# A change to a kernel

A Trainium2 kernel in raw Bass. Each change is traced through the code before it is run; then its result is given, and at the end why.

## The inputs

From the reference program:

~~~python
kernel_name = 'mk_flamingo_gated_d1_seqx_r2_8cf811'
~~~

The reference program's inputs, by name, type and shape:

~~~text
x: float32 [2, 2048, 512]
ctx_1024: float32 [2, 77, 512]
mask_BxS_ff1: float32 [2, 2048]
mask_BxS2_ik0: int32 [2, 77]
g_xattn: float32 [1]
g_ffn: float32 [1]
L0_xattn_Ws: float32 [512, 512]
L0_xattn_W: float32 [512, 512]
L0_xattn_w: float32 [512, 1]
L0_xattn_b: float32 [1, 512]
L0_xattn_Wcw: float32 [1, 512]
L0_xattn_bcw: float32 [1]
L0_xattn_Wcb: float32 [1, 512]
L0_xattn_bcb: float32 [1]
L0_ffn_clip_x: float32 [1]
L0_ffn_clip_down: float32 [1]
L0_ffn_w_gate: float32 [1408, 512]
L0_ffn_w_up: float32 [1408, 512]
L0_ffn_w_down: float32 [512, 1408]
~~~

## The kernel

This version passes the check below. Parts that the changes do not touch are left out, as marked.

~~~python
import concourse.bass as bass
from concourse import mybir
from contextlib import ExitStack
def flamingo_gated_block(nc, x, ctx_in, q_mask, g_xattn, g_ffn, Ws, W, w, b, Wcw, bcw, Wcb, bcb,
                         clip_x, clip_down, w_gate, w_up, w_down, out, h_spill):
    f32 = mybir.dt.float32
    bf16 = mybir.dt.bfloat16
    i32 = mybir.dt.int32
    ALU = mybir.AluOpType
    ACT = mybir.ActivationFunctionType
    AX = mybir.AxisListType.X
    B, S, D = x.shape
    T = ctx_in.shape[1]
    I = w_gate.shape[0]
    P = 128
    TILES = B * S // P
    BT = S // P
    EC = D // P
    IC = I // P
    RB = B * S // 512
    BTL = 4
    SLOTS = 6
    SPILLED = RB - SLOTS
    NEG = -1e30
    PAD = -3e38
    EPS = 1e-5
    QMAX = 127.0
    MAGIC = 12582912.0
    PIECES = B * EC * T
    PER_B = EC * T
    UNIT, NSLOT = 3, 3
    RING = UNIT * NSLOT
    NUNIT = -(-PIECES // UNIT)
    EARLY = 2 * UNIT
    KG = -(-T // 32)
    Q4 = 4
    assert S == Q4 * 512 and B == 2 and D == Q4 * P and T <= 32 * KG
    x_rows = x.rearrange("b s d -> (b s) d")
    out_rows = out.rearrange("b s d -> (b s) d")
    x_tiles = x_rows.rearrange("(t p) d -> p t d", p=P)
    stack = ExitStack()
    with stack:
        def sb(name, shape, dt=f32):
            return stack.enter_context(nc.sbuf_tensor(name, shape, dt))
        def sem(name):
            return stack.enter_context(nc.semaphore(name))
        big = sb("big", [P, SLOTS * IC * 512])
        h_slots = big[:, :].rearrange("p (s i r) -> p s i r", s=SLOTS, i=IC)
        R0 = RING * S
        ring = big[:, 0:R0].rearrange("p (s c) -> p s c", s=RING)
        F0 = R0 + EC * S
        xnT = big[:, R0:F0].rearrange("p (k c) -> p k c", k=EC)
        Z0 = F0 + 2 * S
        feat = big[:, F0:Z0].rearrange("p (s c) -> p s c", s=2)
        rho_sb = big[:, Z0:Z0 + KG * 512].rearrange("p (k c) -> p k c", k=KG)
        e_sb = big[:, Z0 + KG * 512:Z0 + 2 * KG * 512].rearrange("p (c n) -> p c n", c=Q4)
        ws_sb = big[:, Z0:Z0 + EC * D].rearrange("p (k e) -> p k e", k=EC)
        txt = big[0:T, Z0 + EC * D:Z0 + EC * D + B * D].rearrange("p (b d) -> p b d", b=B)
        wgu = sb("wgu", [P, EC * 2 * I], bf16)
        wgu8 = wgu[:, :].rearrange("p (j i) -> p j i", j=EC * 2)
        hq = wgu[:, :].rearrange("p (s i r) -> p s i r", s=2, i=IC)
        wd = sb("wd", [P, IC, D], bf16)
        early = wgu[:, :].bitcast(f32)
        late = wd[:, :, :].rearrange("p i d -> p (i d)").bitcast(f32)
        FIT = EC * I // D
        def x_first(i):
            return early[:, i * D:(i + 1) * D] if i < FIT else late[:, (i - FIT) * D:(i - FIT + 1) * D]
        aux = sb("aux", [P, 7680])
        w_sb = aux[:, 0:2048].rearrange("p (k e) -> p k e", k=EC)
        xs = aux[:, 2048:4096].rearrange("p (s c) -> p s c", s=4)
        wstage = aux[:, 4096:4096 + I]
        wq_sb = aux[:, 5504:5504 + I // 2].bitcast(bf16)
        txtT = aux[:, 4096:4096 + EC * B * T].rearrange("p (k n) -> p k n", k=EC)
        wcb_bc = aux[:, 4736:4736 + 2 * EC * P].rearrange("p (c k m) -> p c k m", c=2, k=EC)
        prod = aux[:, 6272:6272 + 2 * Q4 * KG * 32].rearrange("p (c t n) -> p c t n", c=2, t=Q4)
        sd_bc = aux[:, 4096:4608].rearrange("p (k c) -> p k c", k=EC)
        xqT = aux[:, 0:2048].bitcast(bf16).rearrange("p (s k r) -> p s k r", s=2, k=EC)
        xt = aux[:, 2048:3584].rearrange("p (s c) -> p s c", s=3)
        xu = aux[:, 3584:4608].rearrange("p (s c) -> p s c", s=2)
        x1 = aux[:, 3584:5632].rearrange("p (s c) -> p s c", s=4)
        sg = aux[:, 4608:5632].rearrange("p (s c) -> p s c", s=2)
        xq = aux[:, 5632:6144].bitcast(bf16).rearrange("p (s c) -> p s c", s=2)
        y = aux[:, 5632:7168].rearrange("p (s c) -> p s c", s=3)
        scol = aux[:, 7168:7680]
        ident = sb("ident", [P, P])
        identb = sb("identb", [P, P], bf16)
        bcast = sb("bcast", [P, P])
        atxt = sb("atxt", [P, EC, B * T])
        crow = sb("crow", [P, 2, B, KG * 32])
        wslide = sb("wslide", [P, EC, 63])
        rows16 = sb("rows16", [4 * EC, P])
        cols16 = sb("cols16", [P, 4, EC])
        wcol, bcol, cwcol = cols16[:, 0, :], cols16[:, 1, :], cols16[:, 2:4, :]
        scal = sb("scal", [P, 6])
        tg = sb("tg", [P, 2])
        sig = sb("sig", [P, 2])
        silu_warm = sb("silu_warm", [P, 2])
        maski = sb("maski", [P, KG, B], i32)
        negm = sb("negm", [P, KG, B])
        bn = sb("bn", [P, TILES, 6])
        mean = sb("mean", [P, TILES])
        var = sb("var", [P, TILES])
        rstd = sb("rstd", [P, TILES])
        ta = sb("ta", [P, TILES])
        tb = sb("tb", [P, TILES])
        mxn = sb("mxn", [P, TILES])
        mstd = sb("mstd", [P, TILES])
        smx = sb("smx", [P, Q4, Q4])
        block_sums = sb("block_sums", [P, 3, Q4])
        soft = sb("soft", [P, 3, TILES])
        num, den = soft[:, 0:2, :], soft[:, 2, :]
        gate_ws = sb("gate_ws", [P, 2, TILES])
        resA = sb("resA", [P, TILES])
        resB = sb("resB", [P, TILES])
        alpha = sb("alpha", [P, TILES])
        beta = sb("beta", [P, TILES])
        gmax = sb("gmax", [P, 4])
        wsc = sb("wsc", [P, 4])
        sgu = sb("sgu", [P, IC, 2])
        sgux = sb("sgux", [P, IC, 2])
        sd = sb("sd", [P, EC])
        hm = sb("hm", [P, RB * IC])
        ps = stack.enter_context(nc.psum_tensor("ps", [P, 8 * 512], f32))
        def bank(k):
            return ps[:, k * 512:(k + 1) * 512]
        def bankb(k):
            return bank(k).bitcast(bf16)
        TB, FB, WB, AB, SOFTB = (3, 4), (5, 6), (7, 4), (2, 0, 1, 7), (3, 4, 5, 6)
        y_ready = sem("y_ready")
        out_stored = [sem(f"out_stored{k}") for k in range(3)]
        x_in = [sem(f"x_in{k}") for k in range(BT // 2)]
        xs_in = [sem(f"xs_in{k}") for k in range(4)]
        w_in = [sem(f"w_in{k}") for k in range(2)]
        ws_in = [sem(f"ws_in{k}") for k in range(2)]
        text_in = sem("text_in")
        wq_ready = sem("wq_ready")
        wt_in = sem("wt_in")
        alpha_ready = sem("alpha_ready")
        xu_ready = sem("xu_ready")
        xt_in = [sem(f"xt_in{k}") for k in range(3)]
        h_ready = sem("h_ready")
        h_stored = [sem(f"h_stored{k}") for k in range(SPILLED)]
        x1_ready = sem("x1_ready")
        hq_low = sem("hq_low")
        hq_ready = sem("hq_ready")
        h_loaded = [sem(f"h_loaded{k}") for k in range(SPILLED)]
        cols_in = sem("cols_in")
        cols_transposed = sem("cols_transposed")
        cols_ready = sem("cols_ready")
        pool_step = sem("pool_step")
        consts_ready = sem("consts_ready")
        wslide_ready = sem("wslide_ready")
        scal_in = sem("scal_in")
        mask_in = sem("mask_in")
        scored = sem("scored")
        y_scaled = sem("y_scaled")
        gates_ready = sem("gates_ready")
        xn_transposed = sem("xn_transposed")
        projected = sem("projected")
        xnT_ready = sem("xnT_ready")
        feat_ready = sem("feat_ready")
        max_ready = sem("max_ready")
        sums_ready = sem("sums_ready")
        tanh_done = sem("tanh_done")
# ... lines 165 to 169 left out
        xq_transposed = sem("xq_transposed")
        up_done = sem("up_done")
        xqT_ready = sem("xqT_ready")
        gate_done = sem("gate_done")
        silu_done = sem("silu_done")
        hscale_ready = sem("hscale_ready")
        hu_ready = sem("hu_ready")
        dve_step = sem("dve_step")
        dve_chain = sem("dve_chain")
# ... lines 179 to 201 left out
        block = stack.enter_context(nc.Block())
        order2 = list(range(SPILLED, RB)) + list(range(SPILLED))
        slot2 = [rb % SLOTS for rb in range(SPILLED, RB)] + [SPILLED % SLOTS + k for k in range(SPILLED)]
        cuts = ((0, 3), (3, 6), (6, 9), (9, IC))
        NC = len(cuts)
        LAG = RING + 1
        MAX0_AT = {8 + 2 * i: i for i in range(BT)}
        STATS_AT = {84 + 4 * i: i for i in range(BT)}
        CHAIN_AT = 150
        NORM_AT = {172 + 7 * i: i for i in range(BT)}
        MAX1_AT = {at + 2: i for at, i in NORM_AT.items()}
        COPY_AT = {at + LAG: i for at, i in NORM_AT.items()}
        FEAT_AT = {}
# ... lines 215 to 219 left out
        FEAT_COPY_AT = {at + LAG: f for at, f in FEAT_AT.items()}
        JOBS = [("gu", i) for i in range(IC)] + [("d", i) for i in range(EC)]
        NJOB = len(JOBS)
        QUANT_AT = dict(zip((50, 64, 80, 96, 112, 128, 200, 220, 262, 365, 378, 400, 445, 475, 522), range(NJOB)))
        WT_AT = {at + 1: j for at, j in QUANT_AT.items()}
        WCOPY_AT = {at + 1 + LAG: j for at, j in QUANT_AT.items()}
        WT_BYTES = [16 if kind == "d" else 32 for kind, _ in JOBS]
        RHO_AT = PER_B + RING
        SHIFT_AT = {PER_B + 14 + UNIT * c: c for c in range(Q4)}
        EXP_AFTER = {at // UNIT + 2: c for at, c in SHIFT_AT.items()}
        SUMS_AT = {at + 24: c for at, c in SHIFT_AT.items()}
        MSTD_AT, SD_AT = 530, 545
        def store_out(sp, n):
            rb, j = order2[n // 4], n % 4
            sp.wait_ge(y_ready, n + 1)
            sp.dma_start(out_rows[(4 * rb + j) * P:(4 * rb + j + 1) * P, :], y[:, n % 3, :])\
              .then_inc(out_stored[n % 3], 16)
        @block.sync
        def _(sp):
            def x_pair(g):
                for i in (2 * g, 2 * g + 1):
                    sp.dma_start(x_first(i), x_rows[i * P:(i + 1) * P, :]).then_inc(x_in[g], 16)
            def text_weights(part, cols):
                sp.dma_start(ws_sb[:, :, cols], Ws.rearrange("(k p) e -> p k e", p=P)[:, :, cols]).then_inc(ws_in[part], 16)
            def feat_weights(part, cols):
                sp.dma_start(w_sb[:, :, cols], W.rearrange("(k p) e -> p k e", p=P)[:, :, cols]).then_inc(w_in[part], 16)
# ... lines 246 to 251 left out
            x_pair(1)
            text_weights(0, slice(0, P))
            feat_weights(0, slice(0, P))
            for g in range(2, BT // 2):
                x_pair(g)
            text_weights(1, slice(P, D))
            feat_weights(1, slice(P, D))
            def x_again(n):
                i = n % BT
                sp.dma_start(xs[:, i % 4, :], x_rows[(BT + i) * P:(BT + i + 1) * P, :]).then_inc(xs_in[i % 4], 16)
            def weight_in(job):
                kind, row = JOBS[job]
                if kind == "d":
                    sp.dma_start(wstage[:, :], w_down[row * P:(row + 1) * P, :]).then_inc(wt_in, 16)
                else:
                    sp.dma_start(wstage[:, 0:D], w_gate[row * P:(row + 1) * P, :]).then_inc(wt_in, 16)
                    sp.dma_start(wstage[:, D:2 * D], w_up[row * P:(row + 1) * P, :]).then_inc(wt_in, 16)
# ... lines 269 to 278 left out
                    i = MAX1_AT[p]
                    sp.wait_ge(max_ready, i + 1)
                    sp.wait_ge(xn_transposed, BT + i + 1)
                    x_again(i + 4)
                if p in QUANT_AT and QUANT_AT[p] + 1 < NJOB:
                    sp.wait_ge(wq_ready, QUANT_AT[p] + 1)
                    weight_in(QUANT_AT[p] + 1)
            sp.wait_ge(max_ready, BT)
            sp.wait_ge(xn_transposed, TILES)
            for n in range(TILES):
                if n >= 3:
                    sp.wait_ge(xu_ready, n - 2)
                sp.dma_start(xt[:, n % 3, :], x_rows[n * P:(n + 1) * P, :]).then_inc(xt_in[n % 3], 16)
                r, c = n // 4 - 2, n % 4
                if 0 <= r < SPILLED:
                    sp.wait_ge(h_ready, IC * (r + 1))
                    cut = slice(*cuts[c])
                    sp.dma_start(h_spill[r][:, cut, :], h_slots[:, r, cut, :]).then_inc(h_stored[r], 16)
            for n in range(TILES):
                q, j = n // 4, n % 4
                rb = order2[q]
                m = TILES + n
                sp.wait_ge(x1_ready, n - 2) if n >= 3 else sp.wait_ge(xu_ready, TILES - 2 + n)
                sp.dma_start(xt[:, m % 3, :], x_rows[(4 * rb + j) * P:(4 * rb + j + 1) * P, :])\
                  .then_inc(xt_in[m % 3], 16)
                if n >= 2:
                    store_out(sp, n - 2)
                k, c = (q - 1) // 2, 2 * ((q - 1) % 2) + j // 2
                if q >= 1 and k < SPILLED and j % 2 == 0:
                    if c == 0:
                        sp.wait_ge(h_stored[k], 16 * NC)
                    sp.wait_ge(hq_ready, 4 * (k + 1))
                    cut = slice(*cuts[c])
                    sp.dma_start(h_slots[:, slot2[k], cut, :], h_spill[k][:, cut, :]).then_inc(h_loaded[k], 16)
            for n in range(TILES - 2, TILES):
                store_out(sp, n)
            for s in range(3):
                sp.wait_ge(out_stored[s], 16 * len(range(s, TILES, 3)))
        @block.gpsimd
        def _(pool):
            nc.gpsimd.memset(ident[:, :], 0.0).then_inc(pool_step, 1)
            nc.gpsimd.memset(wslide[:, :, :], 0.0).then_inc(pool_step, 1)
            pool.wait_ge(pool_step, 2)
# ... lines 322 to 330 left out
            for part in range(Q4):
                for k in range(KG):
                    n = min(32, T - 32 * k)
                    pool.dma_start(maski[32 * part:32 * part + n, k, :], q_mask[:, 32 * k:32 * k + n].rearrange("b g -> g b"),
                                   allow_slow_non_contiguous=True).then_inc(mask_in, 16)
        @block.scalar
        def _(act):
            def copy_first(i):
                act.wait_ge(xn_transposed, i + 1)
                nc.scalar.activation(xnT[:, :, i * P:(i + 1) * P], bank(TB[i % 2]).rearrange("p (k c) -> p k c", k=EC),
                                     ACT.Identity).then_inc(xnT_ready, 1)
            def copy_feat_first(part):
                act.wait_ge(projected, part + 1)
                nc.scalar.activation(feat[:, 0, part * 512:(part + 1) * 512], bank(FB[part % 2]), ACT.Identity)\
                  .then_inc(feat_ready, 1)
            def early_tanh(part):
                act.wait_ge(feat_ready, part + 1)
                act.wait_ge(atxt_ready, 1)
                cols = slice(part * 512, (part + 1) * 512)
                for t in range(EARLY):
                    last = nc.scalar.activation(ring[:, t, cols], feat[:, 0, cols], ACT.Tanh, bias=atxt[:, 0, t:t + 1])
                    if part == Q4 - 1 and t % UNIT == UNIT - 1:
                        last.then_inc(tanh_done, 1)
# ... lines 354 to 361 left out
            early_tanh(Q4 - 1)
            act.wait_ge(scal_in, 96)
            nc.scalar.activation(tg[:, :], scal[:, 0:2], ACT.Tanh)
            nc.scalar.activation(sig[:, :], scal[:, 2:4], ACT.Exp, scale=-1.0).then_inc(gates_ready, 1)
            def exp_scores(bt, c):
                act.wait_ge(shifted, Q4 * bt + c + 1)
                nc.scalar.activation(e_sb[:, c, :], e_sb[:, c, :], ACT.Exp).then_inc(exp_done, 1)
            for u in range(EARLY // UNIT, NUNIT):
                n = min(UNIT, PIECES - u * UNIT)
                at = UNIT * (u % NSLOT)
                act.wait_ge(sums_ready, u * UNIT + n - EARLY)
                nc.scalar.activation(ring[:, at:at + n, :], ring[:, at:at + n, :], ACT.Tanh).then_inc(tanh_done, 1)
                if u in EXP_AFTER:
                    exp_scores(0, EXP_AFTER[u])
            for c in range(Q4):
                exp_scores(1, c)
            act.wait_ge(soft_done, 1)
            for c in range(2):
                last = nc.scalar.activation(gate_ws[:, c, :], num[:, c, :], ACT.Tanh, bias=scal[:, 4 + c:5 + c])
            last.then_inc(ws_ready, 1)
            act.wait_ge(gates_ready, 1)
            nc.scalar.activation(silu_warm[:, :], tg[:, :], ACT.Silu)
            act.wait_ge(alpha_ready, 1)
            def scale_x(n):
                act.wait_ge(xt_in[n % 3], 16 * (n // 3 + 1))
                if n >= 2:
                    act.wait_ge(xq_ready, n - 1)
                nc.scalar.activation(xu[:, n % 2, :], xt[:, n % 3, :], ACT.Identity, bias=beta[:, n:n + 1],
                                     scale=alpha[:, n:n + 1]).then_inc(xu_ready, 1)
            def copy_xqT(n):
                rb, j = n // 4, n % 4
                act.wait_ge(xq_transposed, n + 1)
                if rb >= 2 and j == 0:
                    act.wait_ge(up_done, IC * (rb - 1))
                nc.scalar.activation(xqT[:, rb % 2, :, j * P:(j + 1) * P],
                                     bankb(6 + n % 2)[:, 0:D].rearrange("p (k c) -> p k c", k=EC),
                                     ACT.Identity).then_inc(xqT_ready, 1)
            scale_x(0)
            for n in range(4):
                if n + 1 < 4:
                    scale_x(n + 1)
                copy_xqT(n)
            for rb in range(RB):
                for i in range(IC):
                    m = rb * IC + i
                    if rb + 1 < RB and i in (0, 2, 4, 6):
                        scale_x(4 * (rb + 1) + i // 2)
                    act.wait_ge(gate_done, m + 1)
                    if m >= 2:
                        act.wait_ge(h_ready, m - 1)
                    nc.scalar.activation(sg[:, m % 2, :], bank(m % 3), ACT.Silu, scale=sgux[:, i, 0:1])\
                      .then_inc(silu_done, 1)
                    if rb + 1 < RB and i in (3, 5, 7, 9):
                        copy_xqT(4 * (rb + 1) + i // 2 - 1)
            act.wait_ge(hscale_ready, 1)
            def scale_h(q, j):
                if q >= SLOTS and j == 0:
                    act.wait_ge(h_loaded[q - SLOTS], 16 * NC)
                part = h_slots[:, slot2[q], :, j * P:(j + 1) * P]
                nc.scalar.activation(part, part, ACT.Copy, scale=gmax[:, 3:4], bias=MAGIC).then_inc(hu_ready, 1)
            def residual(n):
                m = TILES + n
                rb, j = order2[n // 4], n % 4
                g = 4 * rb + j
                act.wait_ge(xt_in[m % 3], 16 * (m // 3 + 1))
                if n >= 4:
                    act.wait_ge(y_ready, n - 3)
                nc.scalar.activation(x1[:, n % 4, :], xt[:, m % 3, :], ACT.Identity, bias=resB[:, g:g + 1],
                                     scale=resA[:, g:g + 1]).then_inc(x1_ready, 1)
            for j in range(4):
                scale_h(0, j)
            for q in range(RB):
                for j in range(4):
                    if q + 1 < RB:
                        scale_h(q + 1, j)
                    residual(4 * q + j)
        @block.vector
        def _(dve):
            steps = [0]
            def link(ins):
                steps[0] += 1
                ins.then_inc(dve_step, 1)
                dve.wait_ge(dve_step, steps[0])
            v = nc.vector
            def move(dst, src):
                return v.tensor_scalar(dst, src, 1.0, None, ALU.mult)
            def chained(lead, ops):
                for k, op in enumerate(ops):
                    if k:
                        dve.wait_ge(dve_chain, lead + k)
                    ins = op()
                    ins.then_inc(dve_chain, 1)
            def rsqrt_ops(o, a, tmp):
                ops = [lambda: v.tensor_scalar(tmp.bitcast(i32), a.bitcast(i32), 1, None, ALU.logical_shift_right),
                       lambda: v.tensor_scalar(o.bitcast(i32), tmp.bitcast(i32), -1.0, float(0x5f3759df),
                                               ALU.mult, ALU.add)]
                for _ in range(3):
                    ops += [lambda: v.tensor_tensor(tmp, o, o, ALU.mult),
                            lambda: v.scalar_tensor_tensor(tmp, tmp, -0.5, a, ALU.mult, ALU.mult),
                            lambda: v.scalar_tensor_tensor(o, tmp, 1.5, o, ALU.add, ALU.mult)]
                return ops
            def mean_rstd_ops(s):
                st, mn, vr, rs, a, c = bn[:, s, :], mean[:, s], var[:, s], rstd[:, s], ta[:, s], tb[:, s]
                return [lambda: v.tensor_tensor(mn, st[:, :, 1], st[:, :, 4], ALU.add),
                        lambda: v.tensor_scalar(mn, mn, 0.5, None, ALU.mult),
                        lambda: v.tensor_tensor(a, st[:, :, 1], st[:, :, 4], ALU.subtract),
                        lambda: v.scalar_tensor_tensor(a, a, 0.25, a, ALU.mult, ALU.mult),
                        lambda: v.tensor_tensor(c, st[:, :, 2], st[:, :, 5], ALU.add),
                        lambda: v.scalar_tensor_tensor(vr, c, 1.0 / D, a, ALU.mult, ALU.add),
                        lambda: v.tensor_scalar(c, vr, EPS, None, ALU.add)] + rsqrt_ops(rs, c, a)
            STAT = 7 + 2 + 3 * 3
            def stats_of(src, i):
                v.bn_stats(bn[:, i, :], src).then_inc(stats_ready, 1)
            def block_stats(first, n, turn):
                dve.wait_ge(stats_ready, first + n)
                chained(STAT * turn, mean_rstd_ops(slice(first, first + n)))
            def normalise(buf, i, turn):
                dve.wait_ge(dve_chain, STAT * (turn + 1))
                v.tensor_scalar(buf, buf, mean[:, i:i + 1], rstd[:, i:i + 1], ALU.subtract, ALU.mult)\
                 .then_inc(xn_ready, 1)
            def row_max(buf, i):
                dve.wait_ge(xn_ready, i + 1)
                return v.tensor_reduce(mxn[:, i:i + 1], buf, AX, ALU.max, apply_absolute_value=True)
            v.memset(negm[:, :, :], PAD)
            dve.wait_ge(cols_transposed, 1)
# ... lines 487 to 492 left out
            def first_stats(g0, g1, turn):
                for g in range(g0, g1):
                    dve.wait_ge(x_in[g], 32)
                    for i in (2 * g, 2 * g + 1):
                        stats_of(x_first(i), i)
                block_stats(2 * g0, 2 * (g1 - g0), turn)
                for i in range(2 * g0, 2 * g1):
                    normalise(x_first(i), i, turn)
            def text_bias(e):
                dve.wait_ge(txt_projected, e + 1)
                v.tensor_scalar(atxt[:, e, :], bank(AB[e])[:, 0:B * T],
                                bcol[:, e:e + 1], None, ALU.add).then_inc(atxt_ready, 1)
            first_stats(0, 2, 0)
            first_stats(2, 4, 1)
# ... lines 507 to 522 left out
            def add_text(p):
                ph, t = p // T, p % T
                bt, e = ph // EC, ph % EC
                if p >= RING:
                    dve.wait_ge(scored, p - RING + 1)
                v.tensor_scalar(ring[:, p % RING, :], feat[:, ph % 2, :], atxt[:, e, bt * T + t:bt * T + t + 1], None,
                                ALU.add).then_inc(sums_ready, 1)
            def copy_xnT(i):
                dve.wait_ge(xn_transposed, BT + i + 1)
                dve.wait_ge(projected, Q4 * EC)
                v.tensor_copy(xnT[:, :, i * P:(i + 1) * P], bank(TB[i % 2]).rearrange("p (k c) -> p k c", k=EC))\
                 .then_inc(xnT_ready, 1)
            def copy_feat(ph, part):
                n = Q4 * ph + part
                dve.wait_ge(projected, n + 1)
                move(feat[:, ph % 2, part * 512:(part + 1) * 512], bank(FB[n % 2])).then_inc(feat_ready, 1)
            def soft_rho(bt):
                dve.wait_ge(scored, PER_B * (bt + 1))
                for k in range(KG):
                    v.tensor_scalar(rho_sb[:, k, :], bank(k), negm[:, k, bt:bt + 1], None, ALU.add).then_inc(rho_copied, 1)
            def by_tile(t):
                return t.rearrange("p (k r g) -> p r k g", k=KG, r=Q4)
            def soft_shift(bt, c):
                n = Q4 * bt + c
                dve.wait_ge(rho_transposed, n + 1)
                scores = by_tile(bank(SOFTB[c])[:, 0:KG * P])
                v.tensor_reduce(smx[:, c, :], scores, mybir.AxisListType.XY, ALU.max).then_inc(smx_ready, 1)
                dve.wait_ge(smx_ready, n + 1)
                v.tensor_tensor(e_sb[:, c, :].rearrange("p (r k g) -> p r k g", r=Q4, k=KG), scores,
                                smx[:, c, :].unsqueeze(2).unsqueeze(3).to_broadcast([P, Q4, KG, 32]),
                                ALU.subtract).then_inc(shifted, 1)
            def soft_sums(bt, c):
                n = Q4 * bt + c
# ... lines 556 to 563 left out
                dve.wait_ge(soft_step, 3 * n + 1)
                v.tensor_reduce(block_sums[:, 0:2, :], prod, AX, ALU.add).then_inc(soft_step, 1)
                dve.wait_ge(soft_step, 3 * n + 2)
                tiles = soft[:, :, BT * bt:BT * (bt + 1)].rearrange("p n (r c) -> p n r c", c=Q4)
                move(tiles[:, :, :, c], block_sums[:, :, :]).then_inc(soft_step, 1)
            def quantise_weights(job):
# ... lines 570 to 574 left out
                dve.wait_ge(wt_in, sum(WT_BYTES[:job + 1]))
                def scaled():
                    for c in range(parts):
                        part = wstage[:, c * step:(c + 1) * step]
                        last = v.tensor_scalar(part, part, wsc[:, 2 + c:3 + c], MAGIC, ALU.mult, ALU.add)
                    return last
# ... lines 581 to 590 left out
                if job:
                    dve.wait_ge(wq_transposed, job)
                v.tensor_scalar(wq_sb[:, 0:width], whole, MAGIC, QMAX, ALU.subtract, ALU.min).then_inc(wq_ready, 1)
                if kind == "d":
                    move(sd[:, row:row + 1], wsc[:, 0:1])
                else:
                    move(sgu[:, row, :], wsc[:, 0:2])
            def copy_weights(job):
                kind, row = JOBS[job]
                cols = slice(row * P, (row + 1) * P)
                dve.wait_ge(wq_transposed, job + 1)
                if kind == "d":
                    move(wd[:, 0:8, cols], bankb(WB[0]).rearrange("p (j c) -> p j c", j=8))
                    move(wd[:, 8:IC, cols], bankb(WB[1])[:, 0:(IC - 8) * P]
                         .rearrange("p (j c) -> p j c", j=IC - 8)).then_inc(wq_copied, 1)
                else:
                    move(wgu8[:, :, cols], bankb(WB[0]).rearrange("p (j c) -> p j c", j=2 * EC)).then_inc(wq_copied, 1)
            for p in range(EARLY, PIECES):
# ... lines 609 to 639 left out
                if p == MSTD_AT:
                    v.tensor_scalar(mstd[:, :], var[:, :], EPS, None, ALU.add).then_inc(mstd_step, 1)
                    dve.wait_ge(mstd_step, 1)
                    v.tensor_tensor(mstd[:, :], mstd[:, :], rstd[:, :], ALU.mult).then_inc(mstd_step, 1)
                    dve.wait_ge(mstd_step, 2)
                    v.tensor_tensor(mstd[:, :], mstd[:, :], mxn[:, :], ALU.mult)
                    dve.wait_ge(gates_ready, 1)
                    v.tensor_scalar(sig[:, :], sig[:, :], 1.0, None, ALU.add).then_inc(mstd_step, 1)
                    dve.wait_ge(mstd_step, 3)
                    v.reciprocal(sig[:, :], sig[:, :])
                if p == SD_AT:
                    v.tensor_copy(sd_bc, sd[:, :].unsqueeze(2).to_broadcast([P, EC, P])).then_inc(sd_spread, 1)
                if p == SD_AT + LAG + 1:
                    dve.wait_ge(sd_transposed, 1)
                    v.tensor_copy(scol, bank(TB[0])).then_inc(scol_ready, 1)
                if p % T == 0:
                    dve.wait_ge(feat_ready, Q4 * (p // T + 1))
# ... lines 657 to 665 left out
            dve.wait_ge(soft_step, 3 * Q4 * B)
            link(v.reciprocal(den[:, :], den[:, :]))
            v.tensor_tensor(num[:, :, :], num[:, :, :], den[:, :].unsqueeze(1).to_broadcast([P, 2, TILES]), ALU.mult)\
             .then_inc(soft_done, 1)
            dve.wait_ge(ws_ready, 1)
            link(v.tensor_tensor(ta[:, :], gate_ws[:, 0, :], rstd[:, :], ALU.mult))
            link(v.tensor_scalar(resA[:, :], ta[:, :], tg[:, 0:1], 1.0, ALU.mult, ALU.add))
            link(v.tensor_tensor(resB[:, :], resA[:, :], resA[:, :], ALU.mult))
            link(v.tensor_tensor(resB[:, :], resB[:, :], var[:, :], ALU.mult))
            link(v.tensor_scalar(resB[:, :], resB[:, :], EPS, None, ALU.add))
            for op in rsqrt_ops(alpha[:, :], resB[:, :], tb[:, :]):
                link(op())
            link(v.tensor_tensor(alpha[:, :], alpha[:, :], resA[:, :], ALU.mult))
            link(v.tensor_tensor(tb[:, :], mstd[:, :], alpha[:, :], ALU.mult))
            def scale_of(src, c, turn):
                link(v.tensor_reduce(gmax[:, 0:1], src, AX, ALU.max, apply_absolute_value=True))
                v.tensor_copy(bcast[:, :], gmax[:, 0:1].to_broadcast([P, P])).then_inc(max_spread, 1)
                dve.wait_ge(max_transposed, turn)
                link(v.tensor_reduce(gmax[:, 1:2], bank(6)[:, 0:P], AX, ALU.max))
                link(v.tensor_scalar(gmax[:, 2:3], gmax[:, 1:2], sig[:, c:c + 1], 1.0 / QMAX, ALU.mult, ALU.mult))
                link(v.reciprocal(gmax[:, 3:4], gmax[:, 2:3]))
            scale_of(tb[:, :], 0, 1)
            link(v.tensor_scalar(alpha[:, :], alpha[:, :], gmax[:, 3:4], None, ALU.mult))
            link(v.scalar_tensor_tensor(beta[:, :], mean[:, :], -1.0, alpha[:, :], ALU.mult, ALU.mult))
            v.tensor_scalar(sgux[:, :, :], sgu[:, :, :], gmax[:, 2:3], None, ALU.mult).then_inc(alpha_ready, 1)
            def quantise_x(n):
                dve.wait_ge(xu_ready, n + 1)
                link(v.tensor_scalar(xu[:, n % 2, :], xu[:, n % 2, :], MAGIC, MAGIC + QMAX, ALU.add, ALU.min))
                if n >= 2:
                    dve.wait_ge(xq_transposed, n - 1)
                v.tensor_scalar(xq[:, n % 2, :], xu[:, n % 2, :], MAGIC - QMAX - 1.0, MAGIC, ALU.max, ALU.subtract)\
                 .then_inc(xq_ready, 1)
            for n in range(4):
                quantise_x(n)
            link(v.tensor_tensor(tb[:, :], ta[:, :], mean[:, :], ALU.mult))
            link(v.tensor_tensor(tb[:, :], gate_ws[:, 1, :], tb[:, :], ALU.subtract))
            link(v.tensor_scalar(resB[:, :], tb[:, :], tg[:, 0:1], None, ALU.mult))
            for rb in range(RB):
                for i in range(IC):
                    m = rb * IC + i
                    if rb + 1 < RB and i in (1, 3, 5, 7):
                        quantise_x(4 * (rb + 1) + i // 2)
                    dve.wait_ge(silu_done, m + 1)
                    dve.wait_ge(up_done, m + 1)
                    if rb >= SLOTS and i == 0:
                        dve.wait_ge(h_stored[rb - SLOTS], 16 * NC)
                    v.scalar_tensor_tensor(h_slots[:, rb % SLOTS, i, :], bank(3 + m % 3), sgux[:, i, 1:2],
                                           sg[:, m % 2, :], ALU.mult, ALU.mult).then_inc(h_ready, 1)
                    dve.wait_ge(h_ready, m + 1)
                    v.tensor_reduce(hm[:, m:m + 1], h_slots[:, rb % SLOTS, i, :], AX, ALU.max,
                                    apply_absolute_value=True).then_inc(dve_step, 1)
                    steps[0] += 1
            dve.wait_ge(dve_step, steps[0])
            scale_of(hm[:, :], 1, 2)
            v.tensor_scalar(scol, scol, gmax[:, 2:3], tg[:, 1:2], ALU.mult, ALU.mult).then_inc(hscale_ready, 1)
            dve.wait_ge(hscale_ready, 1)
            def clip_low(q, j):
                rows = slice(j * P, (j + 1) * P)
                dve.wait_ge(hu_ready, 4 * q + j + 1)
                if q >= 2:
                    dve.wait_ge(down_done, 4 * (q - 2) + j + 1)
                v.tensor_scalar(hq[:, q % 2, :, rows], h_slots[:, slot2[q], :, rows], MAGIC - QMAX - 1.0, MAGIC,
                                ALU.max, ALU.subtract).then_inc(hq_low, 1)
            def clip_high(q, j):
                rows = slice(j * P, (j + 1) * P)
                dve.wait_ge(hq_low, 4 * q + j + 1)
                v.tensor_scalar(hq[:, q % 2, :, rows], hq[:, q % 2, :, rows], QMAX, None, ALU.min)\
                 .then_inc(hq_ready, 1)
            for j in range(4):
                clip_low(0, j)
                clip_high(0, j)
            for q in range(RB):
                for j in range(4):
                    n = 4 * q + j
                    if q + 1 < RB:
                        clip_low(q + 1, j)
                    dve.wait_ge(down_done, n + 1)
                    if n >= 3:
                        dve.wait_ge(out_stored[n % 3], 16 * (n // 3))
                    v.tensor_tensor(y[:, n % 3, :], bank(n % 6), scol, ALU.mult).then_inc(y_scaled, 1)
                    if q + 1 < RB:
                        clip_high(q + 1, j)
                    dve.wait_ge(y_scaled, n + 1)
                    dve.wait_ge(x1_ready, n + 1)
                    v.tensor_tensor(y[:, n % 3, :], y[:, n % 3, :], x1[:, n % 4, :], ALU.add).then_inc(y_ready, 1)
        @block.tensor
        def _(pe):
            mm = nc.tensor.matmul
            def transpose_rows(buf, i):
                pe.wait_ge(xn_ready, i + 1)
                if i >= 2:
                    pe.wait_ge(xnT_ready, i - 1)
                for k in range(EC):
                    last = nc.tensor.transpose(bank(TB[i % 2])[:, k * P:(k + 1) * P], buf[:, k * P:(k + 1) * P], ident[:, :])
                last.then_inc(xn_transposed, 1)
            def project(ph, part):
                n, e = Q4 * ph + part, ph % EC
                pe.wait_ge(xnT_ready, BT * (ph // EC) + 4 * (part + 1))
                if n >= 2:
                    pe.wait_ge(feat_ready, n - 1)
                for k in range(EC):
                    last = mm(bank(FB[n % 2]), w_sb[:, k, e * P:(e + 1) * P], xnT[:, k, part * 512:(part + 1) * 512],
                              start=(k == 0), stop=(k == EC - 1))
                last.then_inc(projected, 1)
            def project_text(e):
                for k in range(EC):
                    last = mm(bank(AB[e])[:, 0:B * T], ws_sb[:, k, e * P:(e + 1) * P],
                              txtT[:, k, :], start=(k == 0), stop=(k == EC - 1))
                last.then_inc(txt_projected, 1)
# ... lines 775 to 810 left out
            def score(p):
                e, t = p // T % EC, p % T
                k, g = t // 32, t % 32
                if p % UNIT == 0:
                    pe.wait_ge(tanh_done, p // UNIT + 1)
                for part in range(Q4):
                    last = mm(bank(k)[32 * part:32 * part + 32, :], wslide[:, e, 31 - g:63 - g],
                              ring[:, p % RING, part * 512:(part + 1) * 512], start=(e == 0 and g == 0), stop=True,
                              skip_group_check=True)
                last.then_inc(scored, 1)
            def transpose_scores(bt, c):
                for k in range(KG):
                    last = nc.tensor.transpose(bank(SOFTB[c])[:, k * P:(k + 1) * P], rho_sb[:, k, c * P:(c + 1) * P],
                                               ident[:, :])
                last.then_inc(rho_transposed, 1)
            def transpose_weights(job):
                kind, _ = JOBS[job]
                pe.wait_ge(wq_ready, job + 1)
                if job:
                    pe.wait_ge(wq_copied, job)
                if kind == "d":
                    chunks = [(c // 8, (c % 8) * P, c * P) for c in range(IC)]
                else:
                    chunks = [(0, (2 * k + g) * P, g * D + k * P) for k in range(EC) for g in range(2)]
                for bk, col, src in chunks:
                    last = nc.tensor.transpose(bankb(WB[bk])[:, col:col + P], wq_sb[:, src:src + P], identb[:, :])
                last.then_inc(wq_transposed, 1)
# ... lines 838 to 867 left out
            FIRST_STEPS = 3
            def transpose_xq(n):
                pe.wait_ge(xq_ready, n + 1)
                if n >= 2:
                    pe.wait_ge(xqT_ready, n - 1)
                for k in range(EC):
                    last = nc.tensor.transpose(bankb(6 + n % 2)[:, k * P:(k + 1) * P],
                                               xq[:, n % 2, k * P:(k + 1) * P], identb[:, :])
                last.then_inc(xq_transposed, 1)
            pe.wait_ge(alpha_ready, 1)
            pe.wait_ge(wq_copied, IC + EC)
            def first_rows(t):
                pe.wait_ge(xqT_ready, t + 1)
                cols = slice(t * P, (t + 1) * P)
                for i in range(FIRST_STEPS):
                    for g in range(2):
                        for k in range(EC):
                            last = mm(bank(3 * g + i)[:, cols], wgu8[:, 2 * k + g, i * P:(i + 1) * P],
                                      xqT[:, 0, k, cols], start=(k == 0), stop=(k == EC - 1))
                        if t == BTL - 1:
                            last.then_inc(up_done if g else gate_done, 1)
            pe.wait_ge(scol_ready, 1)
            transpose_xq(0)
# ... lines 891 to 894 left out
            for rb in range(RB):
                pe.wait_ge(xqT_ready, 4 * (rb + 1))
                for i in range(FIRST_STEPS if rb == 0 else 0, IC):
                    m = rb * IC + i
                    for g in range(2):
                        if m >= 3:
                            pe.wait_ge(silu_done if g == 0 else h_ready, m - 2)
                        for k in range(EC):
                            last = mm(bank(3 * g + m % 3), wgu8[:, 2 * k + g, i * P:(i + 1) * P],
                                      xqT[:, rb % 2, k, :], start=(k == 0), stop=(k == EC - 1))
                        last.then_inc(up_done if g else gate_done, 1)
                    turns = (4, 5, 7, 9) if rb == 0 else (2, 4, 6, 8)
                    if rb + 1 < RB and i in turns:
                        transpose_xq(4 * (rb + 1) + turns.index(i))
            pe.wait_ge(max_spread, 2)
            nc.tensor.transpose(bank(6)[:, 0:P], bcast[:, :], ident[:, :]).then_inc(max_transposed, 1)
            pe.wait_ge(hscale_ready, 1)
            for q in range(RB):
                for j in range(4):
                    n = 4 * q + j
                    if n >= 6:
                        pe.wait_ge(y_scaled, n - 5)
                    pe.wait_ge(hq_ready, n + 1)
                    for i in range(IC):
                        last = mm(bank(n % 6), hq[:, q % 2, i, j * P:(j + 1) * P], wd[:, i, :],
                                  start=(i == 0), stop=(i == IC - 1))
                    last.then_inc(down_done, 1)
_INS = ['x', 'ctx_1024', 'mask_BxS2_ik0', 'g_xattn', 'g_ffn', 'L0_xattn_Ws', 'L0_xattn_W', 'L0_xattn_w',
        'L0_xattn_b', 'L0_xattn_Wcw', 'L0_xattn_bcw', 'L0_xattn_Wcb', 'L0_xattn_bcb', 'L0_ffn_clip_x',
        'L0_ffn_clip_down', 'L0_ffn_w_gate', 'L0_ffn_w_up', 'L0_ffn_w_down']
def kernel(**inputs):
# ... lines 926 to 931 left out
    for name in _INS:
        a = _np.ascontiguousarray(inputs[name])
        arrays[f"in_{name}_dram"] = a
        args.append(nc.dram_tensor(f"in_{name}_dram", a.shape, _mybir.dt.from_np(a.dtype), kind="ExternalInput").ap())
    shape = arrays["in_x_dram"].shape
    out = nc.dram_tensor("out_0_dram", shape, _mybir.dt.float32, kind="ExternalOutput").ap()
    ffn = arrays["in_L0_ffn_w_gate_dram"].shape[0]
    spill = nc.dram_tensor("hidden_spill", (2, 128, ffn // 128, 512), _mybir.dt.float32, kind="Internal").ap()
# ... lines 940 to 943 left out
~~~

## The check

Each version is built for the chip and then run in the instruction-level simulator with its race detector on. The run must end, and the outputs must be finite and agree with the reference within bounds. A version can fail by a data race, a semaphore race, a deadlock, NaN or inf, wrong values, a read of memory that it has not written, or a refusal by the build. The simulator fills memory that was never written with NaN and refuses most reads of bytes that still belong to an earlier tile.

## Change 1, to the kernel above

~~~diff
--- before.py
+++ after.py
@@ -6,6 +6,7 @@
     f32 = mybir.dt.float32
     bf16 = mybir.dt.bfloat16
     i32 = mybir.dt.int32
+    i16 = mybir.dt.int16
     ALU = mybir.AluOpType
     ACT = mybir.ActivationFunctionType
     AX = mybir.AxisListType.X
@@ -26,6 +27,7 @@
     EPS = 1e-5
     QMAX = 127.0
     MAGIC = 12582912.0
+    XSLOT = 7
     PIECES = B * EC * T
     PER_B = EC * T
     UNIT, NSLOT = 3, 3
@@ -46,6 +48,7 @@
             return stack.enter_context(nc.semaphore(name))
         big = sb("big", [P, SLOTS * IC * 512])
         h_slots = big[:, :].rearrange("p (s i r) -> p s i r", s=SLOTS, i=IC)
+        h_int = big[:, :].bitcast(i16).rearrange("p (s i j r) -> p s i j r", s=SLOTS, i=IC, j=4)
         R0 = RING * S
         ring = big[:, 0:R0].rearrange("p (s c) -> p s c", s=RING)
         F0 = R0 + EC * S
@@ -76,7 +79,8 @@
         sd_bc = aux[:, 4096:4608].rearrange("p (k c) -> p k c", k=EC)
         xqT = aux[:, 0:2048].bitcast(bf16).rearrange("p (s k r) -> p s k r", s=2, k=EC)
         xt = aux[:, 2048:3584].rearrange("p (s c) -> p s c", s=3)
-        xu = aux[:, 3584:4608].rearrange("p (s c) -> p s c", s=2)
+        xu = aux[:, 3584:4096].bitcast(i16).rearrange("p (s c) -> p s c", s=2)
+        xres = [aux[:, c:c + D] for c in (2048, 2560, 3072, 0, 512, 1024, 1536)]
         x1 = aux[:, 3584:5632].rearrange("p (s c) -> p s c", s=4)
         sg = aux[:, 4608:5632].rearrange("p (s c) -> p s c", s=2)
         xq = aux[:, 5632:6144].bitcast(bf16).rearrange("p (s c) -> p s c", s=2)
@@ -141,8 +145,9 @@
         h_ready = sem("h_ready")
         h_stored = [sem(f"h_stored{k}") for k in range(SPILLED)]
         x1_ready = sem("x1_ready")
-        hq_low = sem("hq_low")
+        scol_scaled = sem("scol_scaled")
         hq_ready = sem("hq_ready")
+        xr_in = [sem(f"xr_in{k}") for k in range(XSLOT)]
         h_loaded = [sem(f"h_loaded{k}") for k in range(SPILLED)]
         cols_in = sem("cols_in")
         cols_transposed = sem("cols_transposed")
@@ -294,13 +299,24 @@
                     sp.wait_ge(h_ready, IC * (r + 1))
                     cut = slice(*cuts[c])
                     sp.dma_start(h_spill[r][:, cut, :], h_slots[:, r, cut, :]).then_inc(h_stored[r], 16)
+            def residual_in(n):
+                rb, j = order2[n // 4], n % 4
+                if n < 3:
+                    sp.wait_ge(xu_ready, TILES - 2 + n)
+                elif n < XSLOT:
+                    sp.wait_ge(up_done, IC * (RB - 1 if n < 5 else RB))
+                else:
+                    sp.wait_ge(x1_ready, n - XSLOT + 1)
+                sp.dma_start(xres[n % XSLOT], x_rows[(4 * rb + j) * P:(4 * rb + j + 1) * P, :])\
+                  .then_inc(xr_in[n % XSLOT], 16)
+            AHEAD = 4
+            for n in range(AHEAD):
+                residual_in(n)
             for n in range(TILES):
                 q, j = n // 4, n % 4
                 rb = order2[q]
-                m = TILES + n
-                sp.wait_ge(x1_ready, n - 2) if n >= 3 else sp.wait_ge(xu_ready, TILES - 2 + n)
-                sp.dma_start(xt[:, m % 3, :], x_rows[(4 * rb + j) * P:(4 * rb + j + 1) * P, :])\
-                  .then_inc(xt_in[m % 3], 16)
+                if n + AHEAD < TILES:
+                    residual_in(n + AHEAD)
                 if n >= 2:
                     store_out(sp, n - 2)
                 k, c = (q - 1) // 2, 2 * ((q - 1) % 2) + j // 2
@@ -418,15 +434,14 @@
                 if q >= SLOTS and j == 0:
                     act.wait_ge(h_loaded[q - SLOTS], 16 * NC)
                 part = h_slots[:, slot2[q], :, j * P:(j + 1) * P]
-                nc.scalar.activation(part, part, ACT.Copy, scale=gmax[:, 3:4], bias=MAGIC).then_inc(hu_ready, 1)
+                nc.scalar.activation(h_int[:, slot2[q], :, j, 0:P], part, ACT.Copy, scale=gmax[:, 3:4]).then_inc(hu_ready, 1)
             def residual(n):
-                m = TILES + n
                 rb, j = order2[n // 4], n % 4
                 g = 4 * rb + j
-                act.wait_ge(xt_in[m % 3], 16 * (m // 3 + 1))
+                act.wait_ge(xr_in[n % XSLOT], 16 * (n // XSLOT + 1))
                 if n >= 4:
                     act.wait_ge(y_ready, n - 3)
-                nc.scalar.activation(x1[:, n % 4, :], xt[:, m % 3, :], ACT.Identity, bias=resB[:, g:g + 1],
+                nc.scalar.activation(x1[:, n % 4, :], xres[n % XSLOT], ACT.Identity, bias=resB[:, g:g + 1],
                                      scale=resA[:, g:g + 1]).then_inc(x1_ready, 1)
             for j in range(4):
                 scale_h(0, j)
@@ -683,17 +698,20 @@
                 dve.wait_ge(max_transposed, turn)
                 link(v.tensor_reduce(gmax[:, 1:2], bank(6)[:, 0:P], AX, ALU.max))
                 link(v.tensor_scalar(gmax[:, 2:3], gmax[:, 1:2], sig[:, c:c + 1], 1.0 / QMAX, ALU.mult, ALU.mult))
-                link(v.reciprocal(gmax[:, 3:4], gmax[:, 2:3]))
+                scaled = v.reciprocal(gmax[:, 3:4], gmax[:, 2:3])
+                if c:
+                    scaled.then_inc(hscale_ready, 1)
+                else:
+                    link(scaled)
             scale_of(tb[:, :], 0, 1)
             link(v.tensor_scalar(alpha[:, :], alpha[:, :], gmax[:, 3:4], None, ALU.mult))
             link(v.scalar_tensor_tensor(beta[:, :], mean[:, :], -1.0, alpha[:, :], ALU.mult, ALU.mult))
             v.tensor_scalar(sgux[:, :, :], sgu[:, :, :], gmax[:, 2:3], None, ALU.mult).then_inc(alpha_ready, 1)
             def quantise_x(n):
                 dve.wait_ge(xu_ready, n + 1)
-                link(v.tensor_scalar(xu[:, n % 2, :], xu[:, n % 2, :], MAGIC, MAGIC + QMAX, ALU.add, ALU.min))
                 if n >= 2:
                     dve.wait_ge(xq_transposed, n - 1)
-                v.tensor_scalar(xq[:, n % 2, :], xu[:, n % 2, :], MAGIC - QMAX - 1.0, MAGIC, ALU.max, ALU.subtract)\
+                v.tensor_scalar(xq[:, n % 2, :], xu[:, n % 2, :], -QMAX - 1.0, QMAX, ALU.max, ALU.min)\
                  .then_inc(xq_ready, 1)
             for n in range(4):
                 quantise_x(n)
@@ -717,34 +735,26 @@
                     steps[0] += 1
             dve.wait_ge(dve_step, steps[0])
             scale_of(hm[:, :], 1, 2)
-            v.tensor_scalar(scol, scol, gmax[:, 2:3], tg[:, 1:2], ALU.mult, ALU.mult).then_inc(hscale_ready, 1)
-            dve.wait_ge(hscale_ready, 1)
-            def clip_low(q, j):
+            v.tensor_scalar(scol, scol, gmax[:, 2:3], tg[:, 1:2], ALU.mult, ALU.mult).then_inc(scol_scaled, 1)
+            def clip_h(q, j):
                 rows = slice(j * P, (j + 1) * P)
                 dve.wait_ge(hu_ready, 4 * q + j + 1)
                 if q >= 2:
                     dve.wait_ge(down_done, 4 * (q - 2) + j + 1)
-                v.tensor_scalar(hq[:, q % 2, :, rows], h_slots[:, slot2[q], :, rows], MAGIC - QMAX - 1.0, MAGIC,
-                                ALU.max, ALU.subtract).then_inc(hq_low, 1)
-            def clip_high(q, j):
-                rows = slice(j * P, (j + 1) * P)
-                dve.wait_ge(hq_low, 4 * q + j + 1)
-                v.tensor_scalar(hq[:, q % 2, :, rows], hq[:, q % 2, :, rows], QMAX, None, ALU.min)\
-                 .then_inc(hq_ready, 1)
+                v.tensor_scalar(hq[:, q % 2, :, rows], h_int[:, slot2[q], :, j, 0:P], -QMAX - 1.0, QMAX,
+                                ALU.max, ALU.min).then_inc(hq_ready, 1)
             for j in range(4):
-                clip_low(0, j)
-                clip_high(0, j)
+                clip_h(0, j)
+            dve.wait_ge(scol_scaled, 1)
             for q in range(RB):
                 for j in range(4):
                     n = 4 * q + j
                     if q + 1 < RB:
-                        clip_low(q + 1, j)
+                        clip_h(q + 1, j)
                     dve.wait_ge(down_done, n + 1)
                     if n >= 3:
                         dve.wait_ge(out_stored[n % 3], 16 * (n // 3))
                     v.tensor_tensor(y[:, n % 3, :], bank(n % 6), scol, ALU.mult).then_inc(y_scaled, 1)
-                    if q + 1 < RB:
-                        clip_high(q + 1, j)
                     dve.wait_ge(y_scaled, n + 1)
                     dve.wait_ge(x1_ready, n + 1)
                     v.tensor_tensor(y[:, n % 3, :], y[:, n % 3, :], x1[:, n % 4, :], ALU.add).then_inc(y_ready, 1)
~~~

### Trace

1. Hunks in order.
- `i16`, `XSLOT = 7`: constants.
- `h_int`: an int16 view of `big`, shape [P, s, i, 4, 256].
- `xu`: becomes int16 in columns 3584:4096 of `aux`.
- `xres`: seven 512-column buffers at 2048, 2560, 3072, 0, 512, 1024, 1536 of `aux`.
- Semaphores: `hq_low` goes; `scol_scaled` and seven `xr_in` come.
- sync: `residual_in` replaces the second-phase `xt` loads, with four loads ahead of the loop.
- scalar: `scale_h` writes int16 into `h_int`; `residual` reads `xres` and waits on `xr_in`.
- vector: `scale_of` puts `hscale_ready` on the reciprocal when c=1; `quantise_x` becomes one instruction without `link`; `clip_h` replaces `clip_low` and `clip_high`; `scol_scaled` guards `scol`.

2. Constants. The asserts give S=2048, B=2, D=512, hence TILES=32, RB=8 and SPILLED=2. The last entry of `cuts` and the `aux` layout fit IC=11 (I=1408, and 4096+1408=5504 where `wq_sb` starts).

3. Does `h_int` cover the right bytes? One (s, i) block is 512 fp32, or 2048 bytes, or 1024 int16, split as 4 x 256. Block j begins at byte 512j, exactly where `h_slots[..., j*P:(j+1)*P]` begins. `0:P` takes the first 256 of those 512 bytes, so no other j is touched. Within one activation, element k is read at byte 4k and written at byte 2k, so in ascending order the write stays at or behind the read. `clip_h` reads the same view after `hu_ready` 4q+j+1. The bytes close.

4. Values in int16. The fp32 result is divided by max*sig/127, so its size is about 127/sig, inside int16 for an ordinary gate. Rounding previously came from MAGIC and now comes from the cast; the Trainium skill does not say how ScalarE rounds on a cast to int16. This stays open, as a values question only. int16 input and bf16 output are SBUF operands with two immediates on VectorE, and the range -128..127 is exact in bf16.

5. `xu` slots. 512 fp32 columns give 1024 int16, two slots of 512. `scale_x(n)` for n>=2 waits `xq_ready` n-1, so the reader of slot n%2 is finished. `quantise_x` waits `xu_ready` n+1, and `xq` reuse still waits `xq_transposed` n-1. Closed.

6. What did the removed `link` in `quantise_x` also cover? It held VectorE until earlier `hm` reductions were complete. The reduction of slot 0 at rb=0 reads bytes overwritten at rb=6. VectorE is strict FIFO by the Trainium skill's PSUM page, and between them lie many `dve.wait_ge(h_ready, m + 1)` on instructions queued after the reduction; the h_slots overwrite also waits `h_stored`. `steps` falls with its increments, since both lived in `link`. Closed by those waits.

7. `scale_of` with c=1. The reciprocal writes `gmax[:, 3:4]` and increments `hscale_ready` to 1; ACT waits for 1 before `scale_h`. The following `scol` instruction reads `gmax[:, 2:3]`, which was linked. `y` reads `scol` only after `dve.wait_ge(scol_scaled, 1)`. PE also passes at `hscale_ready` 1: banks 0 to 5 were drained before the maximum (`silu_done`, `h_ready`), and the bank 6 reduction was linked. Closed.

8. `xres` upper slots. n=3 and n=4 use columns 0 and 512, half 0 of `xqT`. Half 0 is last used by rb=6; the wait is `up_done` 77 = 11*7, which covers rb 0 to 6. n=5 and n=6 use half 1, last used by rb=7, and wait for 88. n=7 waits `x1_ready` 1, so residual 0 has read slot 0; n=31 (slot 3) waits 25, which covers residual 24. Closed.

9. `xres` lower slots: does the wait name the tile held there? `xt` slot s is columns 2048+512s, and the first phase loads tile n into `n % 3`. So the last occupants are tile 30 in slot 0 (2048), tile 31 in slot 1 (2560), and tile 29 in slot 2 (3072).
The old code wrote `xt[:, m % 3, :]` with m=32+n: n=0 went to slot 2 after `xu_ready` 30 (tile 29 read), n=1 to slot 0 after 31, n=2 to slot 1 after 32. Each fitted.
The new code keeps `sp.wait_ge(xu_ready, TILES - 2 + n)` but writes `xres[n % XSLOT]`: n=0 goes to column 2048 after 30, n=1 to 2560 after 31, n=2 to 3072 after 32.
`xu_ready` 30 says tiles 0 to 29 are scaled. Column 2048 holds tile 30, whose reader `scale_x(30)` raises the count to 31. The write for n=0 is therefore one tile early. The write for n=1 lands on tile 31 after 31, when 32 is needed. Only n=2 is safe.

10. Does anything else order it? Before `residual_in(0)`, SP's last first-phase wait is `xu_ready` 29, for n=31. `x_rows` of tile 30 was issued on SP earlier, but the DMA page says two DMAs are not ordered by sharing a queue, and SP waits on no `xt_in`. `scale_x(30)` waits `xt_in[0]` for its own load, not for `xr_in`. ACT does `scale_x(29)` at rb=6, i=2, then the i=2 and i=3 Silu steps and a `copy_xqT`, each behind `gate_done`, `h_ready` or `xq_transposed`, and only then `scale_x(30)` at i=4. SP is released at the end of `scale_x(29)`, so the new DMA can write 2048:2560 while tile 30 is still to be read. No wait closes this.

11. Remaining places. Each `xr_in` counts one slot, and slot reuse follows its reader: residual n waits 16*(n//7+1). For progress, SP at n=10 needs `x1_ready` 8 for residual_in(14), which ACT gives without the reload; the spill reloads for q=6 finish issuing at q=2, before ACT needs them from q=5. Reloading slot 2 waits `hq_ready` 4, so the int16 data has been read. No cycle appears.

12. Ranking. The certain fault is the unordered write of residual tile 0 over `xt` slot 0 against the ACT read of tile 30 and its load, with tile 31 next. Wrong hidden values would follow from it, but the race detector should meet the two accesses first. The int16 rounding is a lesser open question. The forecast is a data race on `aux` columns 2048:2560.

Verdict before the run: it fails with a data race (chance of passing: 4 in 100).

### Result

The version failed with a data race.

~~~text
RaceCondition: Single-core race (core 0)
WRITE(aux) without proper synchronization with prior op WRITE(aux) that updates xt_in0 to 176, but this WRITE only waited on xt_in0 >= 160. Both are SDMA packets (numbered per (queue, engine) ring, over the whole run, in the order their producers registered them): prior is packets on HWDGE queue of SP (qSPDynamicHW) engines 0,1,2,3,4,5,6,7,8,9,10,11,12,13,14,15 (#121 on engine 0); current is packets on HWDGE queue of SP (qSPDynamicHW) engines 0,1,2,3,4,5,6,7,8,9,10,11,12,13,14,15 (#123 on engine 0): same ring (engine 0), but no packet from #121 up to (not including) #123 carries DMB or WB, and [cut]
Prior Instruction I-266 :  SP DMACopy wait:S[xu_ready]>=28 out=[dt.float32@aux_set+2048:[[7680, 128], [1, 512]]] in=[dt.float32@in_x_dram_set+1966080:[[512, 128], [1, 512]]] queue=qSPDynamicHW mode=Copy oob_is_err=True cce_op=AluOpType.bypass single_packet=False ant_dge_precooked=True  update:S[xt_in0]+=16
Current Instruction I-270 :  SP DMACopy wait:S[xu_ready]>=30 out=[dt.float32@aux_set+2048:[[7680, 128], [1, 512]]] in=[dt.float32@in_x_dram_set+524288:[[512, 128], [1, 512]]] queue=qSPDynamicHW mode=Copy oob_is_err=True cce_op=AluOpType.bypass single_packet=False ant_dge_precooked=True  update:S[xr_in0]+=16
~~~

## Trying a fix

Step 9 found it. I-270 is `residual_in(0)`, released at `xu_ready` 30 onto column 2048; I-266 loads tile 30 there, raising `xt_in0` to 176. A repair must pair buffers with waits 30, 31, 32: columns 3072, 2048, 2560, keeping the loads early and mending n=1 too.

~~~diff
--- before.py
+++ after.py
@@ -81,5 +81,5 @@
         xt = aux[:, 2048:3584].rearrange("p (s c) -> p s c", s=3)
         xu = aux[:, 3584:4096].bitcast(i16).rearrange("p (s c) -> p s c", s=2)
-        xres = [aux[:, c:c + D] for c in (2048, 2560, 3072, 0, 512, 1024, 1536)]
+        xres = [aux[:, c:c + D] for c in (3072, 2048, 2560, 0, 512, 1024, 1536)]
         x1 = aux[:, 3584:5632].rearrange("p (s c) -> p s c", s=4)
         sg = aux[:, 4608:5632].rearrange("p (s c) -> p s c", s=2)
~~~

Each of the first three residual loads now lands on the tile whose `scale_x` raised `xu_ready` to the awaited count: 29, 30, 31. That read had waited for its own load, so both earlier accesses are ordered. Space and slot-reuse counts stay the same, since `xres` keeps its seven buffers. The remaining risk is what the race hid: rounding in the int16 casts, or the in-place narrowing in `scale_h`. Those weigh less than the closed fault. Chance of passing: 90 in 100.

The patched version passed the check.

The pass confirms that buffers at 3072, 2048 and 2560 fit the waits for 30, 31 and 32, in the simulator; the patched version was not run on a chip. The patch cures the fault, and its one line also mends the load for n=1. It adds no wait and gives up no part of the change: the seven buffers and the loads ahead of the loop stay. The pairing is not the only possible repair, as "must" above suggests: with the first list kept, waits for `xu_ready` 31 at n=0 and 32 at n=1 would order the same accesses, each load waiting for one more tile.

## Why change 1 failed

The deciding rule is in the Trainium skill's DMA page: a shared queue does not order two DMA writes; a wait on the earlier one's completion semaphore does. An `xu_ready` count that includes the tile's own `scale_x` supplies that wait through ACT, along with the read. Before the change the same waits were safe because `xt[:, m % 3, :]` with m=32 starts at slot 2.

On a chip. The early load may overwrite tile 30 before ACT reads it (not run).

The trace in hindsight. Step 9 decided it, by pairing each first-phase slot with its last tile and with the count in the wait. Step 10 excluded any other order and included the earlier load, which is the pair the message names.

The message shows only the first of the two early writes. The one over tile 31, which step 9 also names, is gone from the patched version, where column 2560 is written after 32.

The pass settles the int16 rounding doubt of step 4 for the simulator's check only. IC=11 in step 2 is inferred from the layout, and the race does not depend on it.

To carry over. When a buffer list is renumbered but its waits are kept, write down for each first reuse the last tile held at that address and the count its reader raises, and compare that with the wait. A shared DMA queue does not supply the missing order.
